# A change to a kernel

A Trainium2 kernel in Tile for eight cores. Each change is traced through the code before it is run; then its result is given, and at the end why.

## The reference

~~~python
import numpy as np
import jax
import jax.numpy as jnp
def _softmax(x, axis=-1):
    return jax.nn.softmax(x, axis=axis)
def _gelu(x):
    return jax.nn.gelu(x, approximate=True)
def _silu(x):
    return jax.nn.silu(x)
def _sigmoid(x):
    return jax.nn.sigmoid(x)
def _layernorm(x, axis=-1, eps=1e-05):
    m = jnp.mean(x, axis=axis, keepdims=True)
    v = jnp.var(x, axis=axis, keepdims=True)
    return (x - m) / jnp.sqrt(v + eps)
def _scatter_add(tgt, idx, src, axis=0):
    return tgt.at[idx].add(src)
def _segment_sum(src, seg, n):
    return jax.ops.segment_sum(src, seg, n)
kernel_name = 'mk_adj_preln_d2_adj_r2_fa68f9'
def setup_float32(seed: int=0):
    np.random.seed(seed)
    _w = jnp.asarray
    def _rec_inputs():
        import jax
        import jax.numpy as jnp
        _gk = jax.random.key(0)
        x = 7.34e-05 + 1 * jax.random.normal(jax.random.fold_in(_gk, 1), (16, 512, 256), jnp.float32)
        _a = jax.random.bernoulli(jax.random.fold_in(_gk, 2), 0.03125, (512, 512))
        _a = jnp.logical_or(_a, jnp.swapaxes(_a, -1, -2))
        _a = jnp.logical_or(_a, jnp.eye(512, dtype=bool))
        _af = _a.astype(jnp.float32)
        adj = _af
        return (x, adj)
    x, adj = _rec_inputs()
    def _L0_gnn_setup():
        import jax, jax.numpy as jnp
        import numpy as np
        B, N, D, H = (16, 1025, 256, 8)
        LN_EPS = 1e-05
        def _make_mask(key, n):
            n_proto = n - 1
            adj = jax.random.bernoulli(key, 0.03, (n_proto, n_proto)).astype(jnp.float32)
            adj = jnp.clip(adj + adj.T + jnp.eye(n_proto, dtype=jnp.float32), 0.0, 1.0)
            mask = jnp.zeros((n, n), dtype=jnp.float32)
            mask = mask.at[0, :].set(1.0).at[:, 0].set(1.0)
            mask = mask.at[1:, 1:].set(adj)
            return mask
        key = jax.random.key(0)
        ks = jax.random.split(key, 7)
        s = 1.0 / np.sqrt(D)
        return {'x': jax.random.normal(ks[0], (B, N, D), dtype=jnp.float32), 'w_qkv': jax.random.uniform(ks[1], (D, 3 * D), dtype=jnp.float32, minval=-s, maxval=s), 'w_proj': jax.random.uniform(ks[2], (D, D), dtype=jnp.float32, minval=-s, maxval=s), 'b_proj': jnp.zeros((D,), dtype=jnp.float32), 'ln_gamma': jnp.ones((D,), dtype=jnp.float32), 'ln_beta': jnp.zeros((D,), dtype=jnp.float32), 'attn_mask': _make_mask(ks[3], N)}
    _L0_gnn_all = _L0_gnn_setup()
    _L0_gnn_in = {k: v for k, v in _L0_gnn_all.items() if k in ('w_qkv', 'w_proj', 'b_proj', 'ln_gamma', 'ln_beta')}
    del _L0_gnn_all
    def _L1_gnn_setup():
        import jax, jax.numpy as jnp
        import numpy as np
        B, N, D, H = (4, 1024, 256, 8)
        HD = D // H
        key = jax.random.key(0)
        ks = jax.random.split(key, 10)
        x = jax.random.normal(ks[0], (B, N, D), dtype=jnp.float32)
        adj = (jax.random.uniform(ks[1], (N, N)) < 0.1).astype(jnp.float32)
        s = 1.0 / np.sqrt(D)
        Wq = jax.random.normal(ks[2], (D, D), dtype=jnp.float32) * s
        Wk = jax.random.normal(ks[3], (D, D), dtype=jnp.float32) * s
        Wv = jax.random.normal(ks[4], (D, D), dtype=jnp.float32) * s
        Wo = jax.random.normal(ks[5], (D, D), dtype=jnp.float32) * s
        bq = jnp.zeros((D,), jnp.float32)
        bk = jnp.zeros((D,), jnp.float32)
        bv = jnp.zeros((D,), jnp.float32)
        bo = jnp.zeros((D,), jnp.float32)
        return {'x': x, 'adj': adj, 'Wq': Wq, 'bq': bq, 'Wk': Wk, 'bk': bk, 'Wv': Wv, 'bv': bv, 'Wo': Wo, 'bo': bo}
    _L1_gnn_all = _L1_gnn_setup()
    _L1_gnn_in = {k: v for k, v in _L1_gnn_all.items() if k in ('Wq', 'bq', 'Wk', 'bk', 'Wv', 'bv', 'Wo', 'bo')}
    del _L1_gnn_all
    return {'x': x, 'adj': adj, 'L0_gnn_w_qkv': _L0_gnn_in['w_qkv'], 'L0_gnn_w_proj': _L0_gnn_in['w_proj'], 'L0_gnn_b_proj': _L0_gnn_in['b_proj'], 'L0_gnn_ln_gamma': _L0_gnn_in['ln_gamma'], 'L0_gnn_ln_beta': _L0_gnn_in['ln_beta'], 'L1_gnn_Wq': _L1_gnn_in['Wq'], 'L1_gnn_bq': _L1_gnn_in['bq'], 'L1_gnn_Wk': _L1_gnn_in['Wk'], 'L1_gnn_bk': _L1_gnn_in['bk'], 'L1_gnn_Wv': _L1_gnn_in['Wv'], 'L1_gnn_bv': _L1_gnn_in['bv'], 'L1_gnn_Wo': _L1_gnn_in['Wo'], 'L1_gnn_bo': _L1_gnn_in['bo']}
def reference_float32(x, adj, L0_gnn_w_qkv, L0_gnn_w_proj, L0_gnn_b_proj, L0_gnn_ln_gamma, L0_gnn_ln_beta, L1_gnn_Wq, L1_gnn_bq, L1_gnn_Wk, L1_gnn_bk, L1_gnn_Wv, L1_gnn_bv, L1_gnn_Wo, L1_gnn_bo):
    import jax
    import jax.numpy as jnp
    def _L0_gnn_ref(x, w_qkv, w_proj, b_proj, ln_gamma, ln_beta, attn_mask):
        import jax, jax.numpy as jnp
        import numpy as np
        B, N, D, H = (16, 1025, 256, 8)
        LN_EPS = 1e-05
        def _make_mask(key, n):
            n_proto = n - 1
            adj = jax.random.bernoulli(key, 0.03, (n_proto, n_proto)).astype(jnp.float32)
            adj = jnp.clip(adj + adj.T + jnp.eye(n_proto, dtype=jnp.float32), 0.0, 1.0)
            mask = jnp.zeros((n, n), dtype=jnp.float32)
            mask = mask.at[0, :].set(1.0).at[:, 0].set(1.0)
            mask = mask.at[1:, 1:].set(adj)
            return mask
        b, n, d = x.shape
        hd = d // H
        scale = hd ** (-0.5)
        qkv = (x @ w_qkv).reshape(b, n, 3, H, hd).transpose(2, 0, 3, 1, 4)
        q, k, v = (qkv[0], qkv[1], qkv[2])
        attn = jnp.einsum('bhnd,bhmd->bhnm', q, k) * scale
        attn = jnp.where(attn_mask[None, None] == 0, -jnp.inf, attn)
        attn = jax.nn.softmax(attn, axis=-1)
        o = jnp.einsum('bhnm,bhmd->bhnd', attn, v).transpose(0, 2, 1, 3).reshape(b, n, d)
        o = o @ w_proj + b_proj
        mu = jnp.mean(o, axis=-1, keepdims=True)
        var = jnp.mean(jnp.square(o - mu), axis=-1, keepdims=True)
        ln = (o - mu) * jax.lax.rsqrt(var + LN_EPS) * ln_gamma + ln_beta
        return o + ln
    def _L1_gnn_ref(x, adj, Wq, bq, Wk, bk, Wv, bv, Wo, bo):
        import jax, jax.numpy as jnp
        import numpy as np
        B, N, D, H = (4, 1024, 256, 8)
        HD = D // H
        b, n, d = x.shape
        q = (x @ Wq + bq).reshape(b, n, H, HD)
        k = (x @ Wk + bk).reshape(b, n, H, HD)
        v = (x @ Wv + bv).reshape(b, n, H, HD)
        scores = jnp.einsum('bqhd,bkhd->bhqk', q, k) / jnp.sqrt(jnp.float32(HD))
        scores = scores + (1.0 - adj)[None, None, :, :] * -1000000000.0
        attn = jax.nn.softmax(scores, axis=-1)
        out = jnp.einsum('bhqk,bkhd->bqhd', attn, v).reshape(b, n, d)
        return out @ Wo + bo
    h = jnp.maximum(_layernorm(x, axis=-1), 0.0)
    x = x + _L0_gnn_ref(h, L0_gnn_w_qkv, L0_gnn_w_proj, L0_gnn_b_proj, L0_gnn_ln_gamma, L0_gnn_ln_beta, adj)
    h = jnp.maximum(_layernorm(x, axis=-1), 0.0)
    x = x + _L1_gnn_ref(h, adj, L1_gnn_Wq, L1_gnn_bq, L1_gnn_Wk, L1_gnn_bk, L1_gnn_Wv, L1_gnn_bv, L1_gnn_Wo, L1_gnn_bo)
    return x
_drawn_inputs = setup_float32
def setup_float32(seed=0):
    import zlib
    import numpy as np
    out = dict(_drawn_inputs(seed))
    spreads = {'L0_gnn_b_proj': (0.0, 0.1),
     'L0_gnn_ln_gamma': (1.0, 0.2),
     'L0_gnn_ln_beta': (0.0, 0.1),
     'L1_gnn_bq': (0.0, 0.8),
     'L1_gnn_bk': (0.0, 0.8),
     'L1_gnn_bv': (0.0, 0.1),
     'L1_gnn_bo': (0.0, 0.1)}
    factors = {'L1_gnn_Wq': 4.149, 'L1_gnn_Wk': 3.932}
    for name, (base, spread) in spreads.items():
        noise = np.random.default_rng([zlib.crc32(name.encode()), seed]).standard_normal(out[name].shape)
        drawn = base * np.exp(spread * noise) if base else spread * noise
        out[name] = jnp.asarray(drawn.astype(out[name].dtype))
    for name, factor in factors.items():
        out[name] = (out[name] * factor).astype(out[name].dtype)
    return out
def setup_inputs():
    return {k: jnp.asarray(v).astype(jnp.bfloat16) for k, v in setup_float32(0).items()}
def reference(**inputs):
    out = reference_float32(**{k: v.astype(jnp.float32) for k, v in inputs.items()})
    return jax.tree.map(lambda v: v.astype(jnp.bfloat16), out)
~~~

## The kernel

This version passes the check below.

~~~python
import concourse.bass as bass
import concourse.tile as tile
from concourse import mybir
F32 = mybir.dt.float32
BF16 = mybir.dt.bfloat16
ALU = mybir.AluOpType
AF = mybir.ActivationFunctionType
SCALE = 32.0 ** -0.5
EPS = 1e-5
def input_shard_spec():
    return {"x": (("core_a", "core_b", "hbm"), None, None)}
def kernel(tc, ins, outs):
    nc = tc.nc
    out = outs[0]
    with (
        tc.sbuf_pool(name="const", bufs=1) as cp,
        tc.sbuf_pool(name="work", bufs=2) as wp,
        tc.psum_pool(name="ps_s", bufs=2) as ps_s,
        tc.psum_pool(name="ps_o", bufs=1) as ps_o,
        tc.psum_pool(name="ps_m", bufs=2) as ps_m,
    ):
        xs = [cp.tile([128, 4, 256], BF16, name=f"x{b}") for b in range(2)]
        nc.sync.dma_start(out=xs[0][:], in_=ins["x"][0].rearrange("(p t) d -> p t d", t=4))
        W = {}
        wqkv = cp.tile([128, 2, 768], BF16, name="wqkv")
        nc.scalar.dma_start(out=wqkv[:], in_=ins["L0_gnn_w_qkv"][:].rearrange("(c p) n -> p c n", p=128))
        adj = cp.tile([128, 4, 512], BF16, name="adj")
        nc.sync.dma_start(out=adj[:], in_=ins["adj"][:].rearrange("(p t) d -> p t d", t=4))
        nc.sync.dma_start(out=xs[1][:], in_=ins["x"][1].rearrange("(p t) d -> p t d", t=4))
        for n in ("L0_gnn_w_proj", "L1_gnn_Wq", "L1_gnn_Wk", "L1_gnn_Wv", "L1_gnn_Wo"):
            W[n] = cp.tile([128, 2, 256], BF16, name="w" + n)
            nc.gpsimd.dma_start(out=W[n][:], in_=ins[n][:].rearrange("(c p) n -> p c n", p=128))
        bc = {}
        for n in ("L0_gnn_b_proj", "L0_gnn_ln_gamma", "L0_gnn_ln_beta", "L1_gnn_bv", "L1_gnn_bo"):
            bc[n] = cp.tile([128, 256], BF16, name="b" + n)
            nc.gpsimd.dma_start(out=bc[n][:], in_=ins[n][:].unsqueeze(0).broadcast_to([128, 256]))
        bcol = {}
        for n in ("L1_gnn_bq", "L1_gnn_bk"):
            raw = cp.tile([128, 2], BF16, name="r" + n)
            nc.gpsimd.dma_start(out=raw[:], in_=ins[n][:].rearrange("(c p) -> p c", p=128), )
            bcol[n] = cp.tile([128, 2], F32, name="c" + n)
            nc.gpsimd.tensor_copy(bcol[n][:], raw[:])
        ident = cp.tile([128, 128], BF16, name="ident")
        nc.gpsimd.memset(ident[:], 0.0)
        nc.gpsimd.affine_select(out=ident[:], in_=ident[:], compare_op=ALU.not_equal, fill=1.0,
                                base=0, pattern=[[-1, 128]], channel_multiplier=1)
        mhalf = cp.tile([128, 4], F32, name="mhalf")
        nc.gpsimd.memset(mhalf[:], -0.5)
        vaug = {}
        for b in range(2):
            vaug[b] = cp.tile([128, 4, 8, 33], BF16, name=f"vaug{b}")
            nc.gpsimd.memset(vaug[b][:, :, :, 32:33], 1.0)
        maskT = cp.tile([128, 4, 512], BF16, name="maskT")
        for kt in range(4):
            mp = ps_m.tile([128, 4, 128], BF16, name="mp", tag="m")
            for t in range(4):
                nc.tensor.transpose(mp[:, t, :], adj[:, t, :].rearrange("p (a k) -> p a k", k=4)[:, :, kt], ident[:])
            nc.vector.tensor_copy(maskT[:, kt, :], mp[:].rearrange("p t a -> p (t a)"))
        def rstd_of(mv, tag):
            ve = wp.tile([128, 4], F32, name="ve" + tag, tag="ve")
            nc.gpsimd.tensor_scalar(ve[:], mv[:, :, 1], EPS, None, ALU.add)
            rstd = wp.tile([128, 4], F32, name="rstd" + tag, tag="rstd")
            nc.gpsimd.tensor_tensor(rstd[:], ve[:], mhalf[:], ALU.pow)
            nmr = wp.tile([128, 4], F32, name="nmr" + tag, tag="nmr")
            nc.vector.scalar_tensor_tensor(nmr[:], mv[:, :, 0], -1.0, rstd[:], ALU.mult, ALU.mult)
            return rstd, nmr
        def stats(src, tag):
            mv = wp.tile([128, 4, 2], F32, name="mv" + tag, tag="mv")
            for t in range(4):
                st = wp.tile([128, 6], F32, name="st", tag="st", bufs=4)
                nc.vector.bn_stats(st[:], src[:, t, :])
                nc.vector.bn_aggr(mv[:, t, :], st[:])
            return mv
        def prologue(l, b, X):
            tag = f"{l}{b}"
            mv = stats(X, tag)
            rstd, nmr = rstd_of(mv, tag)
            h = wp.tile([128, 4, 256], BF16, name="h" + tag, tag="h")
            for t in range(4):
                nc.gpsimd.tensor_scalar(h[:, t, :], X[:, t, :], rstd[:, t:t + 1], nmr[:, t:t + 1], ALU.mult, ALU.add)
            hp = ps_m.tile([128, 2, 512], BF16, name="hp", tag="m")
            for t in range(4):
                for c in range(2):
                    nc.tensor.transpose(hp[:, c, t * 128:(t + 1) * 128], h[:, t, c * 128:(c + 1) * 128], ident[:])
            hT = wp.tile([128, 2, 512], BF16, name="hT" + tag, tag="hT")
            nc.vector.tensor_scalar(hT[:], hp[:], 0.0, None, ALU.max)
            qT = wp.tile([128, 2, 512], BF16, name="qT" + tag, tag="qT")
            kT = wp.tile([128, 2, 512], BF16, name="kT" + tag, tag="kT")
            for g in range(2):
                for dst, nm, off in ((qT, "q", 0), (kT, "k", 256)):
                    pp = ps_m.tile([128, 512], F32, name="pp", tag="m")
                    for c in range(2):
                        if l == 0:
                            w = wqkv[:, c, off + g * 128: off + (g + 1) * 128]
                        else:
                            w = W["L1_gnn_W" + nm][:, c, g * 128:(g + 1) * 128]
                        nc.tensor.matmul(pp[:], w, hT[:, c, :], start=(c == 0), stop=(c == 1))
                    if l == 0:
                        if nm == "q":
                            nc.scalar.activation(dst[:, g, :], pp[:], AF.Identity)
                        else:
                            nc.vector.tensor_copy(dst[:, g, :], pp[:])
                    else:
                        bia = bcol["L1_gnn_b" + nm][:, g:g + 1]
                        if nm == "q":
                            nc.scalar.activation(dst[:, g, :], pp[:], AF.Identity, bias=bia)
                        else:
                            nc.vector.tensor_scalar(dst[:, g, :], pp[:], bia, None, ALU.add)
            va = vaug[b]
            for tp in range(2):
                vp = ps_m.tile([128, 2, 256], F32, name="vp", tag="m")
                for j in range(2):
                    t = tp * 2 + j
                    for c in range(2):
                        w = wqkv[:, c, 512:768] if l == 0 else W["L1_gnn_Wv"][:, c, :]
                        nc.tensor.matmul(vp[:, j, :], hT[:, c, t * 128:(t + 1) * 128], w, start=(c == 0), stop=(c == 1))
                for j in range(2):
                    t = tp * 2 + j
                    dst = va[:, t, :, 0:32]
                    src = vp[:, j, :].rearrange("p (h d) -> p h d", d=32)
                    if l == 0:
                        nc.vector.tensor_copy(dst, src)
                    else:
                        nc.vector.tensor_tensor(dst, src, bc["L1_gnn_bv"][:].rearrange("p (h d) -> p h d", d=32), ALU.add)
            return qT, kT, va
        def attention(l, b, qT, kT, va):
            osb = wp.tile([128, 4, 256], BF16, name=f"osb{l}{b}", tag="osb")
            for g in range(2):
                O = ps_o.tile([128, 4, 256], F32, name="O", tag="O")
                for kt in range(4):
                    P = wp.tile([128, 4, 512], BF16, name="P", tag="P", bufs=4)
                    for hp in range(2):
                        S = ps_s.tile([128, 2, 512], F32, name="S", tag="S")
                        for j in range(2):
                            h = hp * 2 + j
                            nc.tensor.matmul(S[:, j, :], kT[32 * h:32 * h + 32, g, kt * 128:(kt + 1) * 128],
                                             qT[32 * h:32 * h + 32, g, :], start=True, stop=True)
                        nc.scalar.activation(P[:, 2 * hp:2 * hp + 2, :], S[:], AF.Exp, scale=SCALE)
                    eng = nc.vector
                    eng.tensor_tensor(P[:], P[:], maskT[:, kt, :].unsqueeze(1).broadcast_to([128, 4, 512]), ALU.mult)
                    for qt in range(4):
                        for h in range(4):
                            nc.tensor.matmul(O[:, qt, h * 33:(h + 1) * 33], P[:, h, qt * 128:(qt + 1) * 128],
                                             va[:, kt, 4 * g + h, :], start=(kt == 0 and qt % 2 == 0 and h == 0),
                                             stop=(kt == 3), skip_group_check=True)
                rz = wp.tile([128, 4, 4], F32, name="rz", tag="rz")
                Ov = O[:, :, 0:132].rearrange("p q (h d) -> p q h d", d=33)
                nc.vector.reciprocal(rz[:], Ov[:, :, :, 32])
                for qq in range(4):
                    nc.vector.tensor_tensor(osb[:, qq, g * 128:(g + 1) * 128].rearrange("p (h d) -> p h d", d=32),
                                            Ov[:, qq, :, 0:32], rz[:, qq, :].unsqueeze(2).broadcast_to([128, 4, 32]), ALU.mult)
            return osb
        def project(osb, w):
            op = ps_m.tile([128, 2, 512], BF16, name="op", tag="m")
            for t in range(4):
                for c in range(2):
                    nc.tensor.transpose(op[:, c, t * 128:(t + 1) * 128], osb[:, t, c * 128:(c + 1) * 128], ident[:])
            oT = wp.tile([128, 2, 512], BF16, name="oT", tag="oT")
            nc.vector.tensor_copy(oT[:], op[:])
            res = []
            for tp in range(2):
                pr = ps_m.tile([128, 2, 256], F32, name="pr", tag="m")
                for j in range(2):
                    t = tp * 2 + j
                    for c in range(2):
                        nc.tensor.matmul(pr[:, j, :], oT[:, c, t * 128:(t + 1) * 128], w[:, c, :], start=(c == 0), stop=(c == 1))
                yield tp, pr
        xb = {}
        def bcast2(ap):
            return ap.unsqueeze(1).broadcast_to([128, 2, 256])
        def epi0(b, osb):
            o = wp.tile([128, 4, 256], F32, name=f"o{b}", tag="o")
            for tp, pr in project(osb, W["L0_gnn_w_proj"]):
                nc.vector.tensor_tensor(o[:, 2 * tp:2 * tp + 2, :], pr[:], bcast2(bc["L0_gnn_b_proj"][:]), ALU.add)
            mv = stats(o, f"e{b}")
            rstd, nmr = rstd_of(mv, f"e{b}")
            z = wp.tile([128, 4, 256], BF16, name=f"z{b}", tag="z")
            xo = wp.tile([128, 4, 256], F32, name=f"xo{b}", tag="xo")
            x1 = cp.tile([128, 4, 256], F32, name=f"x1_{b}")
            nc.gpsimd.tensor_tensor(xo[:], o[:], xb[b][:], ALU.add)
            for t in range(4):
                nc.gpsimd.tensor_scalar(z[:, t, :], o[:, t, :], rstd[:, t:t + 1], nmr[:, t:t + 1], ALU.mult, ALU.add)
            nc.vector.tensor_tensor(z[:], z[:], bc["L0_gnn_ln_gamma"][:].unsqueeze(1).broadcast_to([128, 4, 256]), ALU.mult)
            nc.vector.tensor_tensor(x1[:], z[:], xo[:], ALU.add)
            return x1
        every = [cp.tile([128, 8, 1024], BF16, name=f"every{b}") for b in range(2)]
        def epi1(b, osb, x1b):
            fin = wp.tile([128, 4, 256], BF16, name=f"fin{b}", tag="fin")
            for tp, pr in project(osb, W["L1_gnn_Wo"]):
                nc.vector.tensor_tensor(fin[:, 2 * tp:2 * tp + 2, :], pr[:], x1b[:, 2 * tp:2 * tp + 2, :], ALU.add)
            return fin
        for b in range(2):
            xb[b] = cp.tile([128, 4, 256], F32, name=f"xb{b}")
            nc.gpsimd.tensor_tensor(xb[b][:], xs[b][:], bc["L0_gnn_ln_beta"][:].unsqueeze(1).broadcast_to([128, 4, 256]), ALU.add)
        q0 = prologue(0, 0, xs[0])
        q1 = prologue(0, 1, xs[1])
        x1, qk = {}, {}
        osb0 = attention(0, 0, *q0)
        x1[0] = epi0(0, osb0)
        qk[0] = prologue(1, 0, x1[0])
        osb1 = attention(0, 1, *q1)
        x1[1] = epi0(1, osb1)
        qk[1] = prologue(1, 1, x1[1])
        fins = []
        for b in range(2):
            x1b = cp.tile([128, 4, 256], F32, name=f"x1b{b}")
            nc.gpsimd.tensor_tensor(x1b[:], x1[b][:], bc["L1_gnn_bo"][:].unsqueeze(1).broadcast_to([128, 4, 256]), ALU.add)
            osb = attention(1, b, *qk[b])
            fin = epi1(b, osb, x1b)
            with tc.collective(replica_groups=[list(range(8))], shared_outs=[every[b][:]], sems=1) as cc:
                (recv,) = cc.sems
                inc = cc.remote_dma_broadcast_einops(every[b][:], fin[:].rearrange("p t d -> p (t d)"), remote_sem=recv, repeat="R p f -> S p R f")
                cc.wait_inc(recv, inc, acquire=[every[b][:]])
            nc.sync.dma_start(out=out[:].rearrange("(r b) (p t) d -> b p r (t d)", b=2, t=4)[b], in_=every[b][:])
~~~

## The check

Each version is built for the chip and then run in the instruction-level simulator with its race detector on. The run must end, and the outputs must be finite and agree with the reference within bounds. A version can fail by a data race, a semaphore race, a deadlock, NaN or inf, wrong values, a read of memory that it has not written, or a refusal by the build. The simulator fills memory that was never written with NaN and refuses most reads of bytes that still belong to an earlier tile. Tile gives a tile its slot at its first write; tiles of one tag take their slots in the order in which the code first writes them, while other ready work may be reordered; a deadlock over slots is found when the kernel is built.

## Change 1, to the kernel above

~~~diff
--- before.py
+++ after.py
@@ -7,8 +7,11 @@
 AF = mybir.ActivationFunctionType
 SCALE = 32.0 ** -0.5
 EPS = 1e-5
+NEG = -1.0e9
 def input_shard_spec():
     return {"x": (("core_a", "core_b", "hbm"), None, None)}
+def mask_on_pe(l, b, hf, g, kp):
+    return kp == 1 and g == 0
 def kernel(tc, ins, outs):
     nc = tc.nc
     out = outs[0]
@@ -16,30 +19,43 @@
         tc.sbuf_pool(name="const", bufs=1) as cp,
         tc.sbuf_pool(name="work", bufs=2) as wp,
         tc.psum_pool(name="ps_s", bufs=2) as ps_s,
-        tc.psum_pool(name="ps_o", bufs=1) as ps_o,
+        tc.psum_pool(name="ps_o", bufs=2) as ps_o,
         tc.psum_pool(name="ps_m", bufs=2) as ps_m,
     ):
         xs = [cp.tile([128, 4, 256], BF16, name=f"x{b}") for b in range(2)]
-        nc.sync.dma_start(out=xs[0][:], in_=ins["x"][0].rearrange("(p t) d -> p t d", t=4))
+        xv = [ins["x"][b].rearrange("(p t) d -> p t d", t=4) for b in range(2)]
+        wqkv = cp.tile([128, 2, 768], BF16, name="wqkv")
+        adj = cp.tile([128, 4, 512], BF16, name="adj")
+        nc.sync.dma_start(out=xs[0][:, 0:2, :], in_=xv[0][:, 0:2, :])
+        nc.scalar.dma_start(out=xs[0][:, 2:4, :], in_=xv[0][:, 2:4, :])
+        nc.sync.dma_start(out=wqkv[:], in_=ins["L0_gnn_w_qkv"][:].rearrange("(c p) n -> p c n", p=128))
+        nc.scalar.dma_start(out=adj[:], in_=ins["adj"][:].rearrange("(p t) d -> p t d", t=4))
+        nc.sync.dma_start(out=xs[1][:], in_=xv[1])
         W = {}
-        wqkv = cp.tile([128, 2, 768], BF16, name="wqkv")
-        nc.scalar.dma_start(out=wqkv[:], in_=ins["L0_gnn_w_qkv"][:].rearrange("(c p) n -> p c n", p=128))
-        adj = cp.tile([128, 4, 512], BF16, name="adj")
-        nc.sync.dma_start(out=adj[:], in_=ins["adj"][:].rearrange("(p t) d -> p t d", t=4))
-        nc.sync.dma_start(out=xs[1][:], in_=ins["x"][1].rearrange("(p t) d -> p t d", t=4))
         for n in ("L0_gnn_w_proj", "L1_gnn_Wq", "L1_gnn_Wk", "L1_gnn_Wv", "L1_gnn_Wo"):
             W[n] = cp.tile([128, 2, 256], BF16, name="w" + n)
-            nc.gpsimd.dma_start(out=W[n][:], in_=ins[n][:].rearrange("(c p) n -> p c n", p=128))
         bc = {}
         for n in ("L0_gnn_b_proj", "L0_gnn_ln_gamma", "L0_gnn_ln_beta", "L1_gnn_bv", "L1_gnn_bo"):
             bc[n] = cp.tile([128, 256], BF16, name="b" + n)
-            nc.gpsimd.dma_start(out=bc[n][:], in_=ins[n][:].unsqueeze(0).broadcast_to([128, 256]))
-        bcol = {}
+        bcol, braw = {}, {}
         for n in ("L1_gnn_bq", "L1_gnn_bk"):
-            raw = cp.tile([128, 2], BF16, name="r" + n)
-            nc.gpsimd.dma_start(out=raw[:], in_=ins[n][:].rearrange("(c p) -> p c", p=128), )
+            braw[n] = cp.tile([128, 2], BF16, name="r" + n)
             bcol[n] = cp.tile([128, 2], F32, name="c" + n)
-            nc.gpsimd.tensor_copy(bcol[n][:], raw[:])
+        def ldw(n):
+            nc.sync.dma_start(out=W[n][:], in_=ins[n][:].rearrange("(c p) n -> p c n", p=128))
+        def ldb(n):
+            nc.sync.dma_start(out=bc[n][:], in_=ins[n][:].unsqueeze(0).broadcast_to([128, 256]))
+        ldb("L0_gnn_ln_beta")
+        ldw("L0_gnn_w_proj")
+        ldb("L0_gnn_b_proj")
+        ldb("L0_gnn_ln_gamma")
+        for n in ("L1_gnn_Wq", "L1_gnn_Wk", "L1_gnn_Wv"):
+            ldw(n)
+        for n in ("L1_gnn_bq", "L1_gnn_bk"):
+            nc.sync.dma_start(out=braw[n][:], in_=ins[n][:].rearrange("(c p) -> p c", p=128))
+        ldb("L1_gnn_bv")
+        ldw("L1_gnn_Wo")
+        ldb("L1_gnn_bo")
         ident = cp.tile([128, 128], BF16, name="ident")
         nc.gpsimd.memset(ident[:], 0.0)
         nc.gpsimd.affine_select(out=ident[:], in_=ident[:], compare_op=ALU.not_equal, fill=1.0,
@@ -47,57 +63,84 @@
         mhalf = cp.tile([128, 4], F32, name="mhalf")
         nc.gpsimd.memset(mhalf[:], -0.5)
         vaug = {}
-        for b in range(2):
-            vaug[b] = cp.tile([128, 4, 8, 33], BF16, name=f"vaug{b}")
-            nc.gpsimd.memset(vaug[b][:, :, :, 32:33], 1.0)
+        for l in range(2):
+            for b in range(2):
+                vaug[l, b] = cp.tile([128, 4, 8, 33], BF16, name=f"vaug{l}{b}")
+                nc.gpsimd.memset(vaug[l, b][:, :, :, 32:33], 1.0)
+        for n in ("L1_gnn_bq", "L1_gnn_bk"):
+            nc.gpsimd.tensor_copy(bcol[n][:], braw[n][:])
         maskT = cp.tile([128, 4, 512], BF16, name="maskT")
-        for kt in range(4):
-            mp = ps_m.tile([128, 4, 128], BF16, name="mp", tag="m")
-            for t in range(4):
-                nc.tensor.transpose(mp[:, t, :], adj[:, t, :].rearrange("p (a k) -> p a k", k=4)[:, :, kt], ident[:])
-            nc.vector.tensor_copy(maskT[:, kt, :], mp[:].rearrange("p t a -> p (t a)"))
-        def rstd_of(mv, tag):
-            ve = wp.tile([128, 4], F32, name="ve" + tag, tag="ve")
-            nc.gpsimd.tensor_scalar(ve[:], mv[:, :, 1], EPS, None, ALU.add)
-            rstd = wp.tile([128, 4], F32, name="rstd" + tag, tag="rstd")
-            nc.gpsimd.tensor_tensor(rstd[:], ve[:], mhalf[:], ALU.pow)
-            nmr = wp.tile([128, 4], F32, name="nmr" + tag, tag="nmr")
+        maskB = cp.tile([128, 4, 512], BF16, name="maskB")
+        def masks():
+            for kt in range(4):
+                mp = ps_m.tile([128, 4, 128], BF16, name="mp", tag="m")
+                for t in range(4):
+                    nc.tensor.transpose(mp[:, t, :], adj[:, t, :].rearrange("p (a k) -> p a k", k=4)[:, :, kt], ident[:])
+                nc.vector.tensor_copy(maskT[:, kt, :], mp[:].rearrange("p t a -> p (t a)"))
+                nc.gpsimd.tensor_scalar(maskB[:, kt, :], maskT[:, kt, :], -NEG, NEG, ALU.mult, ALU.add)
+        def rstd_of(mv, tag, on_pool=True):
+            n = 2
+            ve = wp.tile([128, n], F32, name="ve" + tag, tag="ve")
+            rstd = wp.tile([128, n], F32, name="rstd" + tag, tag="rstd", bufs=3)
+            nc.gpsimd.tensor_scalar(ve[:], mv[:, :, 1], 1.0, EPS, ALU.mult, ALU.add)
+            nc.gpsimd.tensor_tensor(rstd[:], ve[:], mhalf[:, 0:n], ALU.pow)
+            nmr = wp.tile([128, n], F32, name="nmr" + tag, tag="nmr", bufs=3)
             nc.vector.scalar_tensor_tensor(nmr[:], mv[:, :, 0], -1.0, rstd[:], ALU.mult, ALU.mult)
             return rstd, nmr
         def stats(src, tag):
-            mv = wp.tile([128, 4, 2], F32, name="mv" + tag, tag="mv")
-            for t in range(4):
+            mv = wp.tile([128, 2, 2], F32, name="mv" + tag, tag="mv", bufs=3)
+            for t in range(2):
                 st = wp.tile([128, 6], F32, name="st", tag="st", bufs=4)
                 nc.vector.bn_stats(st[:], src[:, t, :])
                 nc.vector.bn_aggr(mv[:, t, :], st[:])
             return mv
-        def prologue(l, b, X):
-            tag = f"{l}{b}"
+        class Pro:
+            pass
+        def pro_half(l, b, X, hf, pr):
+            if hf == 0:
+                pr.hT = wp.tile([128, 2, 512], BF16, name=f"hT{l}{b}", tag="hT")
+            tag = f"{l}{b}{hf}"
             mv = stats(X, tag)
             rstd, nmr = rstd_of(mv, tag)
-            h = wp.tile([128, 4, 256], BF16, name="h" + tag, tag="h")
-            for t in range(4):
-                nc.gpsimd.tensor_scalar(h[:, t, :], X[:, t, :], rstd[:, t:t + 1], nmr[:, t:t + 1], ALU.mult, ALU.add)
-            hp = ps_m.tile([128, 2, 512], BF16, name="hp", tag="m")
-            for t in range(4):
+            h = wp.tile([128, 2, 256], BF16, name="h" + tag, tag="h", bufs=3)
+            eng = nc.vector if (l == 0 and b == 0) else nc.gpsimd
+            for t in range(2):
+                eng.tensor_scalar(h[:, t, :], X[:, t, :], rstd[:, t:t + 1], nmr[:, t:t + 1], ALU.mult, ALU.add)
+            hp = ps_m.tile([128, 2, 256], BF16, name="hp", tag="m")
+            for t in range(2):
                 for c in range(2):
                     nc.tensor.transpose(hp[:, c, t * 128:(t + 1) * 128], h[:, t, c * 128:(c + 1) * 128], ident[:])
-            hT = wp.tile([128, 2, 512], BF16, name="hT" + tag, tag="hT")
-            nc.vector.tensor_scalar(hT[:], hp[:], 0.0, None, ALU.max)
-            qT = wp.tile([128, 2, 512], BF16, name="qT" + tag, tag="qT")
-            kT = wp.tile([128, 2, 512], BF16, name="kT" + tag, tag="kT")
+            nc.vector.tensor_scalar(pr.hT[:, :, hf * 256:(hf + 1) * 256], hp[:], 0.0, None, ALU.max)
+        def pro_v(l, b, hf, pr):
+            va = vaug[l, b]
+            vp = ps_m.tile([128, 2, 256], F32, name="vp", tag="m")
+            for j in range(2):
+                t = hf * 2 + j
+                for c in range(2):
+                    w = wqkv[:, c, 512:768] if l == 0 else W["L1_gnn_Wv"][:, c, :]
+                    nc.tensor.matmul(vp[:, j, :], pr.hT[:, c, t * 128:(t + 1) * 128], w, start=(c == 0), stop=(c == 1))
+            dst = va[:, 2 * hf:2 * hf + 2, :, 0:32]
+            src = vp[:].rearrange("p t (h d) -> p t h d", d=32)
+            if l == 0:
+                nc.vector.tensor_copy(dst, src)
+            else:
+                bv = bc["L1_gnn_bv"][:].rearrange("p (h d) -> p h d", d=32).unsqueeze(1).broadcast_to([128, 2, 8, 32])
+                nc.vector.tensor_tensor(dst, src, bv, ALU.add)
+        def pro_qk(l, b, pr):
+            pr.qT = wp.tile([128, 2, 512], BF16, name=f"qT{l}{b}", tag="qT")
+            pr.kT = wp.tile([128, 2, 512], BF16, name=f"kT{l}{b}", tag="kT")
             for g in range(2):
-                for dst, nm, off in ((qT, "q", 0), (kT, "k", 256)):
+                for dst, nm, off in ((pr.qT, "q", 0), (pr.kT, "k", 256)):
                     pp = ps_m.tile([128, 512], F32, name="pp", tag="m")
                     for c in range(2):
                         if l == 0:
                             w = wqkv[:, c, off + g * 128: off + (g + 1) * 128]
                         else:
                             w = W["L1_gnn_W" + nm][:, c, g * 128:(g + 1) * 128]
-                        nc.tensor.matmul(pp[:], w, hT[:, c, :], start=(c == 0), stop=(c == 1))
+                        nc.tensor.matmul(pp[:], w, pr.hT[:, c, :], start=(c == 0), stop=(c == 1))
                     if l == 0:
                         if nm == "q":
-                            nc.scalar.activation(dst[:, g, :], pp[:], AF.Identity)
+                            nc.scalar.copy(dst[:, g, :], pp[:])
                         else:
                             nc.vector.tensor_copy(dst[:, g, :], pp[:])
                     else:
@@ -106,109 +149,120 @@
                             nc.scalar.activation(dst[:, g, :], pp[:], AF.Identity, bias=bia)
                         else:
                             nc.vector.tensor_scalar(dst[:, g, :], pp[:], bia, None, ALU.add)
-            va = vaug[b]
-            for tp in range(2):
-                vp = ps_m.tile([128, 2, 256], F32, name="vp", tag="m")
-                for j in range(2):
-                    t = tp * 2 + j
-                    for c in range(2):
-                        w = wqkv[:, c, 512:768] if l == 0 else W["L1_gnn_Wv"][:, c, :]
-                        nc.tensor.matmul(vp[:, j, :], hT[:, c, t * 128:(t + 1) * 128], w, start=(c == 0), stop=(c == 1))
-                for j in range(2):
-                    t = tp * 2 + j
-                    dst = va[:, t, :, 0:32]
-                    src = vp[:, j, :].rearrange("p (h d) -> p h d", d=32)
-                    if l == 0:
-                        nc.vector.tensor_copy(dst, src)
-                    else:
-                        nc.vector.tensor_tensor(dst, src, bc["L1_gnn_bv"][:].rearrange("p (h d) -> p h d", d=32), ALU.add)
-            return qT, kT, va
-        def attention(l, b, qT, kT, va):
-            osb = wp.tile([128, 4, 256], BF16, name=f"osb{l}{b}", tag="osb")
+        def attn_half(l, b, hf, pr):
+            va = vaug[l, b]
+            oT = wp.tile([128, 2, 256], BF16, name=f"oT{l}{b}{hf}", tag="oT")
+            q0 = hf * 256
             for g in range(2):
-                O = ps_o.tile([128, 4, 256], F32, name="O", tag="O")
-                for kt in range(4):
-                    P = wp.tile([128, 4, 512], BF16, name="P", tag="P", bufs=4)
+                O = ps_o.tile([128, 2, 256], F32, name="O", tag="O")
+                for kp in range(2):
+                    pe_mask = mask_on_pe(l, b, hf, g, kp)
+                    P = wp.tile([128, 4, 2, 256], BF16, name="P", tag="P", bufs=6)
+                    mk = maskT[:, 2 * kp:2 * kp + 2, q0:q0 + 256]
                     for hp in range(2):
-                        S = ps_s.tile([128, 2, 512], F32, name="S", tag="S")
-                        for j in range(2):
-                            h = hp * 2 + j
-                            nc.tensor.matmul(S[:, j, :], kT[32 * h:32 * h + 32, g, kt * 128:(kt + 1) * 128],
-                                             qT[32 * h:32 * h + 32, g, :], start=True, stop=True)
-                        nc.scalar.activation(P[:, 2 * hp:2 * hp + 2, :], S[:], AF.Exp, scale=SCALE)
-                    eng = nc.vector
-                    eng.tensor_tensor(P[:], P[:], maskT[:, kt, :].unsqueeze(1).broadcast_to([128, 4, 512]), ALU.mult)
-                    for qt in range(4):
+                        S = ps_s.tile([128, 2, 2, 256], F32, name="S", tag="S")
+                        if pe_mask:
+                            for j in range(2):
+                                nc.tensor.matmul(S[:, j, :, :], ident[:], maskB[:, 2 * kp:2 * kp + 2, q0:q0 + 256],
+                                                 start=True, stop=False, skip_group_check=True)
+                        for k2 in range(2):
+                            kt = kp * 2 + k2
+                            for j in range(2):
+                                h = hp * 2 + j
+                                nc.tensor.matmul(S[:, j, k2, :], pr.kT[32 * h:32 * h + 32, g, kt * 128:(kt + 1) * 128],
+                                                 pr.qT[32 * h:32 * h + 32, g, q0:q0 + 256],
+                                                 start=(not pe_mask and k2 == 0), stop=True, skip_group_check=True)
+                        nc.scalar.activation(P[:, 2 * hp:2 * hp + 2, :, :], S[:], AF.Exp, scale=SCALE)
+                    if not pe_mask:
+                        nc.vector.tensor_tensor(P[:, 0:3], P[:, 0:3], mk.unsqueeze(1).broadcast_to([128, 3, 2, 256]), ALU.mult)
+                        nc.gpsimd.tensor_tensor(P[:, 3], P[:, 3], mk, ALU.mult)
+                    for k2 in range(2):
+                        kt = kp * 2 + k2
                         for h in range(4):
-                            nc.tensor.matmul(O[:, qt, h * 33:(h + 1) * 33], P[:, h, qt * 128:(qt + 1) * 128],
-                                             va[:, kt, 4 * g + h, :], start=(kt == 0 and qt % 2 == 0 and h == 0),
-                                             stop=(kt == 3), skip_group_check=True)
-                rz = wp.tile([128, 4, 4], F32, name="rz", tag="rz")
+                            for j in range(2):
+                                nc.tensor.matmul(O[:, j, h * 33:(h + 1) * 33], P[:, h, k2, j * 128:(j + 1) * 128],
+                                                 va[:, kt, 4 * g + h, :],
+                                                 start=(kp == 0 and k2 == 0 and j == 0 and h == 0),
+                                                 stop=(kp == 1 and k2 == 1), skip_group_check=True)
+                rz = wp.tile([128, 2, 4], F32, name="rz", tag="rz")
                 Ov = O[:, :, 0:132].rearrange("p q (h d) -> p q h d", d=33)
                 nc.vector.reciprocal(rz[:], Ov[:, :, :, 32])
-                for qq in range(4):
-                    nc.vector.tensor_tensor(osb[:, qq, g * 128:(g + 1) * 128].rearrange("p (h d) -> p h d", d=32),
-                                            Ov[:, qq, :, 0:32], rz[:, qq, :].unsqueeze(2).broadcast_to([128, 4, 32]), ALU.mult)
-            return osb
-        def project(osb, w):
-            op = ps_m.tile([128, 2, 512], BF16, name="op", tag="m")
-            for t in range(4):
+                osb = wp.tile([128, 2, 128], BF16, name="osb", tag="osb")
+                nc.vector.tensor_tensor(osb[:].rearrange("p q (h d) -> p q h d", d=32), Ov[:, :, :, 0:32],
+                                        rz[:].unsqueeze(3).broadcast_to([128, 2, 4, 32]), ALU.mult)
+                op = ps_m.tile([128, 256], BF16, name="op", tag="m")
+                for j in range(2):
+                    nc.tensor.transpose(op[:, j * 128:(j + 1) * 128], osb[:, j, :], ident[:])
+                nc.vector.tensor_copy(oT[:, g, :], op[:])
+            return oT
+        def project(oT, w):
+            pr = ps_m.tile([128, 2, 256], F32, name="pr", tag="m")
+            for j in range(2):
                 for c in range(2):
-                    nc.tensor.transpose(op[:, c, t * 128:(t + 1) * 128], osb[:, t, c * 128:(c + 1) * 128], ident[:])
-            oT = wp.tile([128, 2, 512], BF16, name="oT", tag="oT")
-            nc.vector.tensor_copy(oT[:], op[:])
-            res = []
-            for tp in range(2):
-                pr = ps_m.tile([128, 2, 256], F32, name="pr", tag="m")
-                for j in range(2):
-                    t = tp * 2 + j
-                    for c in range(2):
-                        nc.tensor.matmul(pr[:, j, :], oT[:, c, t * 128:(t + 1) * 128], w[:, c, :], start=(c == 0), stop=(c == 1))
-                yield tp, pr
-        xb = {}
-        def bcast2(ap):
-            return ap.unsqueeze(1).broadcast_to([128, 2, 256])
-        def epi0(b, osb):
-            o = wp.tile([128, 4, 256], F32, name=f"o{b}", tag="o")
-            for tp, pr in project(osb, W["L0_gnn_w_proj"]):
-                nc.vector.tensor_tensor(o[:, 2 * tp:2 * tp + 2, :], pr[:], bcast2(bc["L0_gnn_b_proj"][:]), ALU.add)
-            mv = stats(o, f"e{b}")
-            rstd, nmr = rstd_of(mv, f"e{b}")
-            z = wp.tile([128, 4, 256], BF16, name=f"z{b}", tag="z")
-            xo = wp.tile([128, 4, 256], F32, name=f"xo{b}", tag="xo")
-            x1 = cp.tile([128, 4, 256], F32, name=f"x1_{b}")
-            nc.gpsimd.tensor_tensor(xo[:], o[:], xb[b][:], ALU.add)
-            for t in range(4):
+                    nc.tensor.matmul(pr[:, j, :], oT[:, c, j * 128:(j + 1) * 128], w[:, c, :], start=(c == 0), stop=(c == 1))
+            return pr
+        def b2(t):
+            return t[:].unsqueeze(1).broadcast_to([128, 2, 256])
+        xb, x1, x1b = {}, {}, {}
+        def epi0(b, hf, oT):
+            t0 = 2 * hf
+            pr = project(oT, W["L0_gnn_w_proj"])
+            o = wp.tile([128, 2, 256], F32, name=f"o{b}{hf}", tag="o")
+            nc.vector.tensor_tensor(o[:], pr[:], b2(bc["L0_gnn_b_proj"]), ALU.add)
+            mv = stats(o, f"e{b}{hf}")
+            rstd, nmr = rstd_of(mv, f"e{b}{hf}")
+            z = wp.tile([128, 2, 256], BF16, name=f"z{b}{hf}", tag="z")
+            xo = wp.tile([128, 2, 256], F32, name=f"xo{b}{hf}", tag="xo")
+            X1 = cp.tile([128, 2, 256], F32, name=f"x1_{b}{hf}")
+            nc.gpsimd.tensor_tensor(xo[:], o[:], xb[b][:, t0:t0 + 2, :], ALU.add)
+            for t in range(2):
                 nc.gpsimd.tensor_scalar(z[:, t, :], o[:, t, :], rstd[:, t:t + 1], nmr[:, t:t + 1], ALU.mult, ALU.add)
-            nc.vector.tensor_tensor(z[:], z[:], bc["L0_gnn_ln_gamma"][:].unsqueeze(1).broadcast_to([128, 4, 256]), ALU.mult)
-            nc.vector.tensor_tensor(x1[:], z[:], xo[:], ALU.add)
-            return x1
-        every = [cp.tile([128, 8, 1024], BF16, name=f"every{b}") for b in range(2)]
-        def epi1(b, osb, x1b):
-            fin = wp.tile([128, 4, 256], BF16, name=f"fin{b}", tag="fin")
-            for tp, pr in project(osb, W["L1_gnn_Wo"]):
-                nc.vector.tensor_tensor(fin[:, 2 * tp:2 * tp + 2, :], pr[:], x1b[:, 2 * tp:2 * tp + 2, :], ALU.add)
-            return fin
-        for b in range(2):
+            nc.vector.tensor_tensor(z[:], z[:], b2(bc["L0_gnn_ln_gamma"]), ALU.mult)
+            nc.vector.tensor_tensor(X1[:], z[:], xo[:], ALU.add)
+            return X1
+        every = {(b, hf): cp.tile([128, 8, 512], BF16, name=f"every{b}{hf}") for b in range(2) for hf in range(2)}
+        outv = out[:].rearrange("(r b) (p t) d -> b p r (t d)", b=2, t=4)
+        def epi1(b, hf, oT):
+            pr = project(oT, W["L1_gnn_Wo"])
+            fin = wp.tile([128, 2, 256], BF16, name=f"fin{b}{hf}", tag="fin")
+            nc.vector.tensor_tensor(fin[:], pr[:], x1b[b, hf][:], ALU.add)
+            ev = every[b, hf]
+            with tc.collective(replica_groups=[list(range(8))], shared_outs=[ev[:]], sems=1) as cc:
+                (recv,) = cc.sems
+                inc = cc.remote_dma_broadcast_einops(ev[:], fin[:].rearrange("p t d -> p (t d)"), remote_sem=recv, repeat="R p f -> S p R f")
+                cc.wait_inc(recv, inc, acquire=[ev[:]])
+            nc.sync.dma_start(out=outv[b][:, :, hf * 512:(hf + 1) * 512], in_=ev[:])
+        def make_xb(b):
             xb[b] = cp.tile([128, 4, 256], F32, name=f"xb{b}")
             nc.gpsimd.tensor_tensor(xb[b][:], xs[b][:], bc["L0_gnn_ln_beta"][:].unsqueeze(1).broadcast_to([128, 4, 256]), ALU.add)
-        q0 = prologue(0, 0, xs[0])
-        q1 = prologue(0, 1, xs[1])
-        x1, qk = {}, {}
-        osb0 = attention(0, 0, *q0)
-        x1[0] = epi0(0, osb0)
-        qk[0] = prologue(1, 0, x1[0])
-        osb1 = attention(0, 1, *q1)
-        x1[1] = epi0(1, osb1)
-        qk[1] = prologue(1, 1, x1[1])
-        fins = []
+        def make_x1b(b, hf):
+            x1b[b, hf] = cp.tile([128, 2, 256], F32, name=f"x1b{b}{hf}")
+            nc.gpsimd.tensor_tensor(x1b[b, hf][:], x1[b, hf][:], b2(bc["L1_gnn_bo"]), ALU.add)
+        pros = {(l, b): Pro() for l in range(2) for b in range(2)}
+        def pro0(b):
+            for hf in range(2):
+                pro_half(0, b, xs[b][:, 2 * hf:2 * hf + 2, :], hf, pros[0, b])
+            pro_qk(0, b, pros[0, b])
+            for hf in range(2):
+                pro_v(0, b, hf, pros[0, b])
+        def layer0(b):
+            for hf in range(2):
+                oT = attn_half(0, b, hf, pros[0, b])
+                x1[b, hf] = epi0(b, hf, oT)
+                pro_half(1, b, x1[b, hf], hf, pros[1, b])
+                pro_v(1, b, hf, pros[1, b])
+            pro_qk(1, b, pros[1, b])
+        pro0(0)
+        masks()
+        make_xb(0)
+        make_xb(1)
+        pro0(1)
+        layer0(0)
+        layer0(1)
         for b in range(2):
-            x1b = cp.tile([128, 4, 256], F32, name=f"x1b{b}")
-            nc.gpsimd.tensor_tensor(x1b[:], x1[b][:], bc["L1_gnn_bo"][:].unsqueeze(1).broadcast_to([128, 4, 256]), ALU.add)
-            osb = attention(1, b, *qk[b])
-            fin = epi1(b, osb, x1b)
-            with tc.collective(replica_groups=[list(range(8))], shared_outs=[every[b][:]], sems=1) as cc:
-                (recv,) = cc.sems
-                inc = cc.remote_dma_broadcast_einops(every[b][:], fin[:].rearrange("p t d -> p (t d)"), remote_sem=recv, repeat="R p f -> S p R f")
-                cc.wait_inc(recv, inc, acquire=[every[b][:]])
-            nc.sync.dma_start(out=out[:].rearrange("(r b) (p t) d -> b p r (t d)", b=2, t=4)[b], in_=every[b][:])
+            for hf in range(2):
+                make_x1b(b, hf)
+        for b in range(2):
+            for hf in range(2):
+                oT = attn_half(1, b, hf, pros[1, b])
+                epi1(b, hf, oT)
~~~

### Trace

1. The diff, in order.
- `NEG`, `mask_on_pe`: true for `kp == 1 and g == 0`.
- `ps_o` goes from 1 to 2 buffers.
- Loads: `xs[0]` comes in two halves on two queues; weights and biases move from gpsimd to sync; `raw` becomes `braw[n]`.
- `vaug` is keyed by layer and batch, four tiles.
- `maskB` is new; `masks()` writes both masks.
- `rstd_of` and `stats` handle two token tiles; tags `rstd`, `nmr`, `mv` get 3 slots.
- The prologue splits into `pro_half`, `pro_v`, `pro_qk`.
- `attn_half` takes 256 queries; P is [128,4,2,256] with 6 slots; the mask multiply is split over two engines; `op` is transposed per g.
- The epilogues work per half; there are four `every` tiles and four collectives, with `fin` still at 2 slots.
- The call order changes to `pro0`, `masks`, `layer0`, then layer 1.

2. PSUM space. S is 2·2·256·4 = 4096 bytes, 2 banks, times 2 slots = 4. O is 2·256·4 = 2048 bytes, 1 bank, times 2 = 2. The largest of tag m (`pp`, `vp`, `pr`) is 2048 bytes, 1 bank, times 2 = 2. The sum is 8 of 8 banks. `hp` and `mp` are 1024 bytes and `op` 512.

3. SBUF. P is 6·4 KiB = 24 KiB, `every` 4·8 KiB = 32 KiB as before, `maskB` adds 4 KiB, and two more `vaug` add about 4 KiB. The growth is small.

4. Loads against readers. `xs[0][:, 0:2, :]` and `xs[0][:, 2:4, :]` together cover all four t. Each `W[n]` and `bc[n]` has an `ldw` or `ldb` call: five weights and five biases counted. `braw[n]` is loaded before `nc.gpsimd.tensor_copy(bcol[n][:], braw[n][:])`. None casts, so the sync queue is legal. The bias load has 256 two-byte runs, far under 65,535 per engine.

5. Prologue shapes. `hT` is allocated at hf 0; hf 0 writes columns 0:256 and hf 1 256:512. `pro_v` at hf 1 reads t = 2, 3, columns 256:512. In `layer0`, `pro_v(1, b, hf, ...)` follows `pro_half` of the same hf, and `pro_qk` follows both. All of `hT` is written before q and k read it.
The `hT` slots go 00, 01, 10, 11. `hT10` first writes after attention on (0,0,0), when `hT00`'s last reader in `pro0(0)` precedes it in code. `qT10` takes `qT00`'s slot after both halves of (0,0); `qT11` takes `qT01`'s after (0,1). No tile needs a slot whose release lies later in the code.

6. Score matmuls without PE mask. `start=(not pe_mask and k2 == 0)`: S[:, j] is exactly bank j. k2=0 clears bank j and writes columns 0:256; k2=1 finds clear bits in 256:512 and overwrites. Row group is `h = hp*2 + j`, so each bank sees only one row tile in a slot's life here. The two row tiles of an S tile go to different banks.

7. With PE mask (g=0, kp=1). `nc.tensor.matmul(S[:, j, :, :], ident[:], maskB[...], start=True, ...)` fills 512 columns of bank j; then both k2 matmuls add with start False. Is the index right? P[key, h, k2, q] is otherwise multiplied by `maskT[:, 2*kp+k2, q0+q]`, and `maskB` uses the same slice, identity keeping the key partition. `maskB` is 1·1e9 − 1e9 = 0 for an edge, −1e9 otherwise. After scale, exp of about −1.8e8 saturates low to 0; identity zeros times −1e9 stay finite. Each query's sum is over keys of kp 0 and 1 and the diagonal is an edge, so no row sum vanishes.

8. Do a 128-row matmul and a 32-row one in the same bank collide? The Trainium skill states the collision for different row tiles of one tiling mode; these two share row group h, since the 128-row one uses every row group, and matmuls start and end in program order. The skill does not measure mixed modes. This stays a small risk.

9. O. One bank; start only at kp=0, k2=0, j=0, h=0. The next, h=0 j=1, overwrites clear bits at column 256. Last trip kp=1 k2=1 adds. A new hazard is that P[:, 3] is finished by gpsimd and P[:, 0:3] by vector: could the h=3 matmul get ahead of the clearing one? Two TensorE instructions on one bank of a tensor keep their queue order under Tile, so the h=0 clear stays first. With kp=1 nothing clears.

10. Operands. `tensor_tensor` on `P[:, 0:3]` has free dims 3,2,256 with mask step 0 outermost. `osb` write: Ov is the single PSUM input, dims 2,4,32; `rz` is in SBUF. `dst` of `pro_v` is 2,8,32 with `bv` in SBUF. All three have at most three free dims. Every input starts at partition 0. New gpsimd operands `maskB`, `maskT`, `P`, `mk` lie in SBUF. `h` on vector takes two fp32 pointer scalars.

11. Small tags. `rstd` of `rstd_of(mv, f"e{b}{hf}")` is consumed by z before the following `pro_half`'s uses complete; three slots suffice. `ve` at 2 slots has readers immediately behind. In tag m every tile is evacuated before two more first writes, `op` and `pr` included. `oT` first writes at g=0's copy; its reader `project` follows before two further ones. No cycle is seen.

12. Transposed output. `op[:, j*128:(j+1)*128]` goes to `oT[:, g, :]`; channel chunk c in `project` equals g (4 heads of 32). `pr[:, j]` is token tile 2hf+j, matching `xb[b][:, t0:t0+2, :]`, and `outv[b][:, :, hf*512:...]` is t = 2hf, 2hf+1.

13. Collectives. Each has its own `every[b, hf]`, so no receive buffer repeats. `fin` has four tiles on 2 slots: fin of (1,0) reuses (0,0)'s. `cc.wait_inc(recv, inc, acquire=...)` counts arrivals here, not completion of this core's sends. Does the write of the third `fin` wait for the first send's reads? The send names `fin[:]` as its input, and Tile's release of a tile depends on all its accessors. How it times a remote send's completion is not printed, nor whether the four `recv` semaphores are distinct. Nothing printed shows a fault.

14. The PSUM sum is exact, clears cover what they must, and every new buffer has a writer. The riskiest new access is the reuse of `fin` slots behind a remote send, closed by the accessor-based release; second is the mask matmul sharing bank j with a row-tiled one, held by in-order matmuls. A pass is forecast, with a race at slot reuse as the main alternative.

Verdict before the run: it passes the check (chance of passing: 78 in 100).

### Result

The version passed the check.

## Why change 1 passed

A near version gave wrong values:

~~~text
AssertionError: relative error 5.607828e-01 > 2e-2
assert 0.5607827516817129 < 0.02
~~~

From that version to this one:

~~~diff
--- before.py
+++ after.py
@@ -64,7 +64,8 @@
         nc.gpsimd.memset(mhalf[:], -0.5)
         vaug = {}
-        for b in range(2):
-            vaug[b] = cp.tile([128, 4, 8, 33], BF16, name=f"vaug{b}")
-            nc.gpsimd.memset(vaug[b][:, :, :, 32:33], 1.0)
+        for l in range(2):
+            for b in range(2):
+                vaug[l, b] = cp.tile([128, 4, 8, 33], BF16, name=f"vaug{l}{b}")
+                nc.gpsimd.memset(vaug[l, b][:, :, :, 32:33], 1.0)
         for n in ("L1_gnn_bq", "L1_gnn_bk"):
             nc.gpsimd.tensor_copy(bcol[n][:], braw[n][:])
@@ -112,5 +113,5 @@
             nc.vector.tensor_scalar(pr.hT[:, :, hf * 256:(hf + 1) * 256], hp[:], 0.0, None, ALU.max)
         def pro_v(l, b, hf, pr):
-            va = vaug[b]
+            va = vaug[l, b]
             vp = ps_m.tile([128, 2, 256], F32, name="vp", tag="m")
             for j in range(2):
@@ -150,5 +151,5 @@
                             nc.vector.tensor_scalar(dst[:, g, :], pp[:], bia, None, ALU.add)
         def attn_half(l, b, hf, pr):
-            va = vaug[b]
+            va = vaug[l, b]
             oT = wp.tile([128, 2, 256], BF16, name=f"oT{l}{b}{hf}", tag="oT")
             q0 = hf * 256
~~~

The weak place is the new order in `layer0`. For hf 0 it runs `attn_half(0, b, 0, ...)`, `epi0`, `pro_half(1, ...)` and then `pro_v(1, b, 0, ...)`. Only afterwards does hf 1 run `attn_half(0, b, 1, ...)`, which still needs layer 0's values for all four key tiles.

`pro_v` writes `va[:, 2 * hf:2 * hf + 2, :, 0:32]`, at hf 0 tiles 0 and 1. With `va = vaug[b]` those are the tiles that the second layer 0 half reads at kp=0. It multiplies layer 0 weights by layer 1 values there, while tiles 2 and 3 still hold layer 0. Column 32 stays 1.0, so the result is finite. Tile orders the accesses as the code writes them, so this is no race but a correctly ordered wrong read. That fits the near version's `relative error 5.607828e-01 > 2e-2`; the message names no buffer, but the two versions differ only in this key.

`vaug[l, b]` gives each layer its own tile, four in all, each with its own memset of the ones column. Which value a read sees follows from the order of the accesses in the code, because Tile tracks the dependencies between accesses to a tile in that order. In the kernel before the change one `vaug[b]` sufficed, because `attention(0, b, ...)` read it for all queries before `prologue(1, b, ...)` rewrote it.

On a chip. No chip run of this version is shown, and a pass in the simulator leaves that open.

The trace in hindsight. The forecast was right, but the trace did not reach the place that decides it. Step 1 noted "`vaug` is keyed by layer and batch, four tiles" and step 3 counted its bytes; step 5 followed `layer0` for `hT` and the slots of `qT` only and did not ask who reads the values after `pro_v(1, b, 0, ...)`. Step 13 rested on unprinted send timing and semaphores; step 8 on mixed row tiles that no skill page measures. The pass shows only that the simulator reported no fault at either place; nothing printed says whether it models a clash of mixed row tiles. Step 14 ranked `fin` first, where the near version shows the value tile was the sharper risk.

To carry over. When a change splits a phase into halves and starts the next layer between them, list every buffer that both layers write and check that the later half of the first layer does not still read it. Ordering by the framework keeps such a read free of races but not correct.
